# A change to a kernel

A Trainium2 kernel in raw Bass. Each change is traced through the code before it is run; then its result is given, and at the end why.

## The inputs

From the reference program:

~~~python
kernel_name = 'mk_perceiver_d2_seqx_r4_be4b20'
~~~

The reference program's inputs, by name, type and shape:

~~~text
x: float32 [1, 256, 512]
ctx_512: float32 [1, 4096, 128]
L0_xattn_Wq: float32 [512, 512]
L0_xattn_Wkv_expand: float32 [1024, 128]
L0_xattn_Wout: float32 [512, 512]
L0_attn_Wq: float32 [512, 512]
L0_attn_bq: float32 [512]
L0_attn_Wk: float32 [128, 512]
L0_attn_bk: float32 [128]
L0_attn_Wv: float32 [128, 512]
L0_attn_bv: float32 [128]
L0_attn_Wo: float32 [512, 512]
L0_attn_bo: float32 [512]
L0_attn_qn_w: float32 [32]
L0_attn_kn_w: float32 [32]
L0_attn_scale: float32 []
L0_ffn_router_w: float32 [32, 512]
L0_ffn_w_gate: float32 [32, 512, 192]
L0_ffn_w_up: float32 [32, 512, 192]
L0_ffn_w_down: float32 [32, 192, 512]
L1_xattn_Wq: float32 [2048, 512]
L1_xattn_w_kc_q: float32 [16, 128, 384]
L1_xattn_w_kc_kv: float32 [16, 128, 128]
L1_xattn_W_qr: float32 [16, 384, 64]
L1_xattn_W_kr: float32 [16, 128, 64]
L1_xattn_Wo: float32 [512, 2048]
L1_attn_W_in: float32 [512, 2320]
L1_attn_conv_w: float32 [4, 1280]
L1_attn_conv_b: float32 [1280]
L1_attn_dt_bias: float32 [16]
L1_attn_A_log: float32 [16]
L1_attn_D: float32 [16]
L1_attn_norm_scale: float32 [1024]
L1_attn_W_out: float32 [1024, 512]
L1_ffn_w_gate_up: float32 [2816, 512]
L1_ffn_w_down: float32 [512, 1408]
~~~

## The kernel

This version passes the check below. Parts that the changes do not touch are left out, as marked.

~~~python
from contextlib import ExitStack
import concourse.bass as bass
from concourse import mybir
P = 128
D = 512
KT = D // P
T = 256
NT = T // P
CD = 128
L = 4096
NH, HD = 16, 32
KVH = 4
# ... lines 13 to 17 left out
NE, TOPK, FI = 32, 8, 192
XH, XK, XQ, XR = 16, 128, 384, 64
# ... lines 20 to 22 left out
DI, DS, SH, HP, CONV = 1024, 128, 16, 64, 4
XBC = DI + 2 * DS
CT = XBC // P
IT = DI // P
DIN = DI + XBC + SH
FF = 1408
GT, DT, FT = 2 * FF // P, D // P, FF // P
# ... lines 30 to 33 left out
BLOCKS = KT * GT + FT * DT
BG = 8
# ... lines 36 to 44 left out
        self.engine, self.sem, self.n, self.base = engine, sem, 0, 0
# ... lines 46 to 49 left out
class Marks:
    def __init__(self, sem, **counts):
        self.sem, self.before, n = sem, {}, 0
        for name, count in counts.items():
            self.before[name] = n
            n += count
    def at(self, name, k):
        return self.before[name] + k
def perceiver(nc, a, out):
    ctx = ExitStack()
    with ctx:
        def sb(name, shape, dt=F32, at=ctx):
            return at.enter_context(nc.sbuf_tensor(name, shape, dt))
        def sem(name):
            return ctx.enter_context(nc.semaphore(name))
        PS = ctx.enter_context(nc.psum_tensor("PS", [P, 8, 512], F32))
        PSb = PS[:].rearrange("p b n -> p (b n)").bitcast(BF16).rearrange("p (b n) -> p b n", b=8)
        x = sb("x", [P, NT, D])
        xn = sb("xn", [P, NT, D])
        xnT = sb("xnT", [P, KT, T])
        ident = sb("ident", [P, P])
        ln_st = sb("ln_st", [P, NT, 6])
        ln_mv = sb("ln_mv", [P, NT, 2])
        ln_ve = sb("ln_ve", [P, NT])
        ln_rs = sb("ln_rs", [P, NT])
        mhalf = sb("mhalf", [P, NT])
        early = ExitStack()
        kvr = sb("kvr", [P, L // P, CD], F32, early)
# ... lines 78 to 83 stand in the diff
        wqA = A("wqA", [P, KT, D]); wkvA = A("wkvA", [P, 2 * D]); woA = A("woA", [P, KT, D])
        ctxT = A("ctxT", [P, T])
        kTA = A("kTA", [P, KT, T]); vA = A("vA", [P, NT, D]); qTA = A("qTA", [P, KT, T])
        maskA = A("maskA", [P, NT, T]); maskB = A("maskB", [P, NT, T])
        sm = A("sm", [P, 2, 4, 512]); pr = A("pr", [P, 2, 4, 512])
        mx = A("mx", [P, 8]); nmx = A("nmx", [P, 2, 8]); sums = A("sums", [P, NT, NH]); rec = A("rec", [P, NT, NH])
        PT = A("PT", [P, 4, 3, P])
        on = A("on", [P, NT, D]); oT = A("oT", [P, KT, T])
        wqkvB = A("wqkvB", [P, KT, QKV]); woB = A("woB", [P, KT, D])
        bqkv = A("bqkv", [P, QKV]); boB = A("boB", [P, D]); nw = A("nw", [P, NH + KVH, HD])
# ... lines 94 to 101 left out
        arena.close()
        arena = ExitStack()
# ... lines 104 to 113 left out
        arena.close()
        arena = ExitStack()
# ... lines 116 to 118 left out
        both = arena
        arena = ExitStack()
# ... lines 121 to 123 left out
        arena.close()
        arena = ExitStack()
# ... lines 126 to 128 left out
        kcv = A("kcv", [P, 2, CD]); woX = A("woX", [P, 2, D]); w3 = A("w3", [P, 2, D]); cT = A("cT", [P, 2, T])
        cmax = A("cmax", [P, NT, NCH]); nmX = A("nmX", [P, 2, NT]); csum = A("csum", [P, 2, NT, NCH]); recX = A("recX", [P, 2, NT])
        wrow1 = xn
        wrow2 = A("wrow2", [RB2, FF])
        wint1 = A("wint1", [RB1 // 2, 2, D], BF16); wint2 = A("wint2", [RB2, FF], BF16)
        rounding = A("rounding", [P, 2]); wmax, wscale, winv = (A(n, [RB1 // 2, 3]) for n in ("wmax", "wscale", "winv"))
        blocks = nc.dram_tensor("blocks", [BLOCKS * P, P], BF16)
        s_rows = nc.dram_tensor("s_rows", [2 * FF + D], F32)
        arena.close()
        both.close()
# ... lines 139 to 145 stand in the diff
        wout = A("wout", [P, IT, D])
        cw = A("cw", [P, CT, CONV]); cb = A("cb", [P, CT]); dtb = A("dtb", [P, SH]); alog = A("alog", [P, SH]); dskip = A("dskip", [P, SH])
        ns = A("ns", [P, IT])
        xp = A("xp", [P, CT, CONV - 1 + T]); cv = A("cv", [P, CT, T]); act_ = A("act_", [P, CT, T])
        zs = A("zs", [P, NT, DI]); xs = A("xs", [P, NT, DI]); xdt = A("xdt", [P, NT, DI]); y = A("y", [P, NT, DI])
        dtv = A("dtv", [P, NT, SH]); dta = A("dta", [P, NT, SH]); dte = A("dte", [P, NT, SH]); dts = A("dts", [P, NT, SH])
        dtq = A("dtq", [P, NT, SH]); dtp = A("dtp", [P, NT, SH]); av = A("av", [P, NT, SH])
        after = A("after", [P, P]); upto = A("upto", [P, T]); gm = A("gm", [P, 3 * P])
        ua = A("ua", [P, 2, 3, P]); ones = A("ones", [P, P]); decay = A("decay", [P, 2, 3 * P]); mh = A("mh", [P, 2, 3 * P])
        ss = A("ss", [P, NT]); yrs = A("yrs", [P, NT])
        yT = cv
        arena.close()
        arena = ExitStack()
# ... lines 159 to 163 left out
        arena.close()
        quant.close()
# ... lines 166 to 185 left out
        kvT_ps = sem("kvT_ps"); kvTH_ready = sem("kvTH_ready"); kvTL_ready = sem("kvTL_ready"); kvH_ready = sem("kvH_ready"); kvL_ready = sem("kvL_ready")
        qtab_in = sem("qtab_in")
        wqX_in, kcq_in, wr2_in, wo2_in = ([sem(f"{n}{b}") for b in range(2)] for n in ("wqX_in", "kcq_in", "wr2_in", "wo2_in"))
        p1_done = sem("p1_done"); p2_done = sem("p2_done"); p3_done = sem("p3_done"); p4_done = sem("p4_done")
        qh_ready = sem("qh_ready"); qm_ready = sem("qm_ready"); qb_ready = sem("qb_ready"); qr_ready = sem("qr_ready"); qp_ready = sem("qp_ready")
        qsH_ready = sem("qsH_ready"); rec_ready = sem("rec_ready"); qsL_ready = sem("qsL_ready")
        sX_ps = sem("sX_ps"); sX_out = sem("sX_out"); nm_ready = sem("nm_ready"); exp_done = sem("exp_done")
        t_done = sem("t_done"); pH_ready = sem("pH_ready"); pL_ready = sem("pL_ready"); v_done = sem("v_done")
        cT_ready = sem("cT_ready"); w3_ps = sem("w3_ps"); w3_ready = sem("w3_ready"); oX_ps = sem("oX_ps"); oX_added = sem("oX_added")
        csum_done = sem("csum_done")
# ... lines 196 to 213 stand in the diff
        def wait(eng, s, value):
            if not (isinstance(value, int) and value <= 0):
                eng.wait_ge(s, value)
        def pairs(eng, step, first=1):
            for i in range(first):
                for b in range(2):
                    step(2 * i + b, i, b)
            with eng.Fori(first, PAIRS // 2 - 1) as i:
                for b in range(2):
                    step(i * 2 + b, i, b)
            for b in range(2):
                step(PAIRS - 2 + b, PAIRS // 2 - 1, b)
        block = ctx.enter_context(nc.Block())
        def ctx_chunk(sp, c):
            rows = slice(c * CC * P, (c + 1) * CC * P)
# ... lines 229 to 232 left out
        def _(sp):
# ... lines 234 to 245 left out
            sp.dma_start(scB[:], a["scale"].partition_broadcast(P)).then_inc(smallB_in, 16)
# ... lines 247 to 255 left out
            def expert_weights(n, i, b):
                wait(sp, d_ready, n - 1)
                wait(sp, wL_ready, 2 * n - 2)
# ... lines 259 to 261 left out
            def token_weights(n, i, b):
                wait(sp, hw_ready, n - 1)
# ... lines 264 to 302 left out
            pairs(sp, head_loads, 2)
# ... lines 304 to 312 left out
            rows1 = blocks[0:KT * GT * P].rearrange("(k n p j) d -> n p j k d", k=KT, n=XH, j=2)
            rows2 = blocks[KT * GT * P:].rearrange("(m n p) d -> n p m d", m=FT, n=XH)
# ... lines 315 to 326 left out
            sp.dma_start(win[:], a["win"].rearrange("(k p) n -> p k n", p=P)).then_inc(win_in, 16)
# ... lines 328 to 334 left out
                if not last:
                    load_rows(n + 1)
            pairs(sp, out_loads)
            sp.wait_ge(x_done, 4)
            sp.dma_start(cw[:], a["cw"]).then_inc(ssm_in, 16)
            sp.dma_start(cb[:], a["cb"]).then_inc(ssm_in, 16)
            sp.dma_start(dtb[:], a["dtb"].partition_broadcast(P)).then_inc(ssm_in, 16)
            sp.dma_start(alog[:], a["alog"].partition_broadcast(P)).then_inc(ssm_in, 16)
            sp.dma_start(dskip[:], a["dskip"].partition_broadcast(P)).then_inc(ssm_in, 16)
# ... lines 344 to 355 stand in the diff
            sp.dma_start(out.rearrange("o (t p) d -> p (o t) d", p=P), x[:]).then_inc(stored, 16)
            sp.wait_ge(stored, 16)
        @block.gpsimd
        def _(pool):
            step = Chain(pool, pool_step)
            pool.memset(mhalf[:], -0.5).then_inc(consts_ready, 1)
            step(pool.memset(ident[:], 0.0))
            pool.affine_select(out=ident[:], in_=ident[:], compare_op=ALU.not_equal, fill=1.0, base=0,
                               pattern=[[-1, P]], channel_multiplier=1).then_inc(consts_ready, 1)
# ... lines 365 to 374 left out
            for c in range(L // P // CC):
# ... lines 376 to 386 left out
                ins = pool.tensor_tensor(dst, dst, crot[:], ALU.add)
                step(ins)
                pool.sem_inc(ctx_used, 1)
# ... lines 390 to 396 left out
            def pool_pair(n, i, b):
# ... lines 398 to 401 left out
                wait(pool, hL_ready, n)
                pool.tensor_tensor(hw[:], hu[:], wb[:, b], ALU.mult).then_inc(hw_ready, 1)
            split_down(0, 0, 0)
            pairs(pool, pool_pair)
            rstd(3)
            def round_rows(n, i, b):
# ... lines 408 to 411 left out
                pool.tensor_tensor(wrow1[0:RB1 // 2], wrow1[0:RB1 // 2], rounding[0:RB1 // 2].unsqueeze(2).broadcast_to([RB1 // 2, 2, D]), ALU.add)
                pool.tensor_tensor(wrow2[:], wrow2[:], rounding[0:RB2, 0:1].broadcast_to([RB2, FF]), ALU.add).then_inc(wrnd_ready, 1)
                pool.wait_ge(wrnd_ready, n + 1)
                wait(pool, wint_stored, n * 80)
# ... lines 416 to 418 left out
            pairs(pool, round_rows)
            rstd(4)
            step(pool.memset(after[:], 1.0))
            pool.affine_select(out=after[:], in_=after[:], compare_op=ALU.is_gt, fill=0.0, base=0, pattern=[[-1, P]],
                               channel_multiplier=1).then_inc(ssm_consts, 1)
            step(pool.memset(upto[:], 1.0))
            pool.affine_select(out=upto[:], in_=upto[:], compare_op=ALU.is_ge, fill=0.0, base=0, pattern=[[1, T]],
                               channel_multiplier=-1).then_inc(ssm_consts, 1)
            pool.tensor_copy(identb[:], ident[:]).then_inc(identb_ready, 1)
            step(pool.memset(ones[:], 1.0))
            step(pool.memset(xp[:, :, 0:CONV - 1], 0.0))
            pool.sem_inc(ssm_consts, 1)
            pool.wait_ge(ssm_dve.sem, ssm_dve.at("a", 1))
            pool.wait_ge(ssm_consts, 3)
            avh = av[:].transpose([0, 2, 1])
            def pool_ssm(n, i, b):
                wait(pool, d_ps, n - 1)
# ... lines 436 to 438 left out
            pairs(pool, pool_ssm)
            pool.wait_ge(ssm_act.sem, ssm_act.at("xs", NT))
            for t in range(NT):
                pool.tensor_tensor(y[:, t].rearrange("p (h c) -> p h c", c=HP), xs[:, t].rearrange("p (h c) -> p h c", c=HP),
                                   dskip[:].unsqueeze(2).broadcast_to([P, SH, HP]), ALU.mult).then_inc(skip_ready, 1)
# ... lines 444 to 450 left out
        def _(act):
            act.wait_ge(kvA_ps, 1)
            act.activation(kTA[:], PS[:, 0:2, :].rearrange("p b (h t) -> p (b h) t", t=T), ACT.Copy).then_inc(kvA_ready, 1)
            act.activation(vA[:], PS[:, 2:4, :], ACT.Copy).then_inc(kvA_ready, 1)
            for k in range(2):
                act.wait_ge(xnT_ps, k + 1)
                act.activation(xnT[:], PS[:, 0:2, :].rearrange("p b (h t) -> p (b h) t", t=T), ACT.Copy).then_inc(xnT_ready, 1)
                if k == 0:
                    act.wait_ge(q_ps, 1)
                    act.activation(qTA[:], PS[:, 4:6, :].rearrange("p b (h t) -> p (b h) t", t=T), ACT.Copy).then_inc(q_ready, 1)
                else:
# ... lines 462 to 464 left out
                    act.activation(qkT[:, 0:4, :], PS[:, 4:6, :].rearrange("p b (h t) -> p (b h) t", t=T), ACT.Copy).then_inc(qkT_ready, 1)
                    act.activation(qkT[:, 4, :], PS[:, 6, 0:T], ACT.Copy).then_inc(qkT_ready, 1)
                def exps(t):
                    act.wait_ge(max_ready, 4 * k + t + 1)
                    for j in range(4):
                        for q in range(NT):
                            ins = act.activation(pr[:, t % 2, j, q * T:(q + 1) * T], sm[:, t % 2, j, q * T:(q + 1) * T], ACT.Exp,
                                                 bias=nmx[:, t % 2, 2 * j + q:2 * j + q + 1], accum_out=sums[:, q, 4 * t + j:4 * t + j + 1])
                    ins.then_inc(p_ready, 1)
                exps(0)
                for t in range(4):
                    if t < 3:
                        exps(t + 1)
                    for j in (1, 3):
                        act.wait_ge(pT_ps, 16 * k + 4 * t + j + 1)
                        act.activation(PT[:, j], PS[:, 5, 0:3 * P].rearrange("p (b t) -> p b t", t=P), ACT.Copy).then_inc(pT_odd, 1)
                act.wait_ge(oT_ps, k + 1)
                act.activation(oT[:], PS[:, 0:2, :].rearrange("p b (h t) -> p (b h) t", t=T), ACT.Copy).then_inc(oT_ready, 1)
            act.wait_ge(xnT_ps, 3)
            src = PS[:, 0:2, :].rearrange("p b (h t) -> p (b h) t", t=T)
            act.activation(xnT[:], src, ACT.Copy).then_inc(xnT_ready, 1)
            act.wait_ge(xnT_ready, 3)
            act.activation(xH[:], xnT[:], ACT.Copy).then_inc(xH_ready, 1)
            def split_gate_up(n, i, b):
                act.wait_ge(raw_in[b], (i + 1) * 48)
                wait(act, gu_done, n - 1)
                act.activation(gH[:, b].rearrange("p k m n -> p (k m n)"), rawG[:, b], ACT.Copy).then_inc(wH_ready, 1)
                act.activation(uH[:, b].rearrange("p k m n -> p (k m n)"), rawU[:, b], ACT.Copy).then_inc(wH_ready, 1)
                wait(act, down_done, n - 1)
                act.activation(dH[:, b].rearrange("p m n -> p (m n)"), rawD[:, b], ACT.Copy).then_inc(dH_ready, 1)
            def act_pair(n, i, b):
# ... lines 496 to 498 left out
                wait(act, hu_ready, n)
                act.activation(sg[:], PS[:, 3 * b:3 * b + 3, 0:T], ACT.Silu).then_inc(sg_ready, 1)
                act.wait_ge(hw_ready, n + 1)
                wait(act, down_done, n - 1)
                act.activation(hH[:, b], hw[:], ACT.Copy).then_inc(hH_ready, 1)
            split_gate_up(0, 0, 0)
            act.wait_ge(lmax_ready, 1)
            for t in range(NT):
                ins = act.activation(ex[:, t], PS[:, 6, t * NE:(t + 1) * NE], ACT.Exp, bias=lmx[:, t:t + 1])
            ins.then_inc(ex_ready, 1)
            act.wait_ge(wT_ps, 1)
            act.activation(wT[:], PS[0:NE, 7, 0:T], ACT.Copy).then_inc(wT_ready, 1)
            pairs(act, act_pair)
            act.wait_ge(x_done, 3)
            act.activation(kvH[:], kvr[:], ACT.Copy).then_inc(kvH_ready, 1)
            for c in range(NCH):
                act.wait_ge(kvT_ps, c + 1)
                act.activation(kvTH[:, c * CH:(c + 1) * CH], PS[:, c % 4, :], ACT.Copy).then_inc(kvTH_ready, 1)
            act.wait_ge(xnT_ps, 4)
            act.activation(xnT[:], PS[:, 4:6, :].rearrange("p b (h t) -> p (b h) t", t=T), ACT.Copy).then_inc(xnT_ready, 1)
            def act_head(n, i, b):
                if not (isinstance(n, int) and n + 1 >= XH):
                    act.wait_ge(p1_done, n + 2)
                    wait(act, p2_done, n)
                    act.activation(qh[:, 1 - b], PS[:, 1 - b, 0:T], ACT.Copy).then_inc(qh_ready, 1)
                if not (isinstance(n, int) and n < 2):
                    low_rank(n - 2)
            def low_rank(n):
                act.wait_ge(p3_done, n + 1)
                wait(act, p4_done, n)
                act.activation(qr[:], PS[0:XR, 6, 0:T], ACT.Copy).then_inc(qr_ready, 1)
                act.wait_ge(p4_done, n + 1)
                act.activation(qp[:, n], PS[:, 7, 0:T], ACT.Copy).then_inc(qp_ready, 1)
            act.wait_ge(p1_done, 1)
            act.activation(qh[:, 0], PS[:, 0, 0:T], ACT.Copy).then_inc(qh_ready, 1)
            pairs(act, act_head, 2)
            low_rank(XH - 2)
            low_rank(XH - 1)
            def stage_query(n, b):
                act.activation(qsH[:, b], qp[:, n], ACT.Copy).then_inc(qsH_ready, 1)
            def exps_of(n, b, c):
                for q in range(NT):
                    at = sp_[:, q, c * CH:(c + 1) * CH]
                    ins = act.activation(at, at, ACT.Exp, bias=nmX[:, b, q:q + 1], accum_out=csum[:, b, q, c:c + 1])
                ins.then_inc(exp_done, 1)
            def context_out(n, b):
                act.wait_ge(v_done, n * NCH + NCH)
                act.activation(cT[:, b], PS[:, 6, 0:T], ACT.Copy).then_inc(cT_ready, 1)
            def act_scores(n, i, b):
                act.wait_ge(nm_ready, n + 1)
                wait(act, csum_done, n - 1)
                exps_of(n, b, 0)
                for c in range(NCH):
# ... lines 552 to 554 left out
                    wait(act, v_done, n * NCH + (c - 1))
                    act.activation(pH[:, c % 2], PS[:, 2 + 2 * (c % 2):4 + 2 * (c % 2), :].rearrange("p k (h t) -> p (k h) t", t=T),
                                   ACT.Copy).then_inc(pH_ready, 1)
                    if c == 0 and not (isinstance(n, int) and n == 0):
                        context_out(n - 1, 1 - b)
                    if c == 4:
                        act.wait_ge(w3_ps, n + 1)
                        act.activation(w3[:, b], PS[:, 7, :], ACT.Copy).then_inc(w3_ready, 1)
                    if c == 5 and not (isinstance(n, int) and n + 2 >= XH):
                        stage_query(n + 2, b)
            act.wait_ge(qp_ready, XH)
            for b in range(2):
                stage_query(b, b)
            pairs(act, act_scores)
            context_out(XH - 1, 1)
# ... lines 570 to 587 stand in the diff
            def act_ssm(n, i, b):
                act.wait_ge(d_ps, n + 1)
                wait(act, mh_ready, n - 1)
                act.activation(decay[:, b], PS[:, 6 + b, 0:3 * P], ACT.Exp).then_inc(decay_ready, 1)
            pairs(act, act_ssm)
            act.wait_ge(late_dve.sem, late_dve.at("y", 1))
            for t in range(NT):
                ins = act.activation(xdt[:, t], y[:, t], ACT.Square, accum_out=ss[:, t:t + 1])
            ins.then_inc(late_act.sem, 1)
            for m in range(IT):
                act.wait_ge(late_pe.sem, late_pe.at("yT", m // 4 + 1))
                act.activation(yT[:, m], PS[:, 4 + m // 2, (m % 2) * T:(m % 2 + 1) * T], ACT.Copy, scale=ns[:, m:m + 1]).then_inc(late_act.sem, 1)
            act.wait_ge(late_dve.sem, late_dve.at("xr", NT))
            act.activation(xq[:], xr[:], ACT.Copy, bias=-ROUND).then_inc(late_act.sem, 1)
            act.wait_ge(late_pe.sem, late_pe.at("xqT", 1))
            act.activation(xqT[:], PSb[:, 0, :].rearrange("p (k t) -> p k t", t=T), ACT.Copy).then_inc(late_act.sem, 1)
            for n in range(4 * NT):
# ... lines 605 to 607 left out
                act.activation(sgF[:, n % 2], gs[:, n % 2], ACT.Silu, scale=sx[:, n // 4:n // 4 + 1]).then_inc(late_act.sem, 1)
            for t in range(NT):
                act.wait_ge(hr_ready, t + 1)
                act.activation(hq[:, t], hr[:, t], ACT.Copy, bias=-ROUND).then_inc(late_act.sem, 1)
            for g in range(3):
                k = 4 if g < 2 else 3
                act.wait_ge(late_pe.sem, late_pe.at("hqT", g + 1))
                act.activation(hqT[:, 4 * g:4 * g + k], PSb[:, 4 + g, 0:k * T].rearrange("p (k t) -> p k t", t=T), ACT.Copy).then_inc(late_act.sem, 1)
        @block.vector
        def _(dve):
            step = Chain(dve, dve_step)
            def layer_norm(k):
# ... lines 620 to 622 left out
                step(dve.tensor_scalar(ln_ve[:], ln_mv[:, :, 1], LN_EPS, None, ALU.add))
                dve.sem_inc(ln_var, 1)
# ... lines 625 to 628 left out
            def attention(k, scale, mask, head_major):
                def masked(t):
                    dve.wait_ge(s_ps, 4 * k + t + 1)
                    step(dve.scalar_tensor_tensor(sm[:, t % 2], PS[:, 0:4, :], scale,
                                                  mask[:].rearrange("p q t -> p (q t)").unsqueeze(1).broadcast_to([P, 4, 512]),
                                                  ALU.mult, ALU.add))
                    dve.sem_inc(s_masked, 1)
                    step(dve.tensor_reduce(mx[:], sm[:, t % 2].rearrange("p j (q t) -> p (j q) t", q=NT), AX.X, ALU.max))
                    step(dve.tensor_scalar(nmx[:, t % 2], mx[:], -1.0, None, ALU.mult))
                    dve.sem_inc(max_ready, 1)
# ... lines 639 to 655 left out
                for q in range(NT):
                    step(dve.tensor_tensor(x[:, q, :], x[:, q, :], PS[:, 2 + q, :], ALU.add))
                dve.sem_inc(x_done, 1)
# ... lines 659 to 664 left out
            for q in range(NT):
                step(dve.tensor_tensor(x[:, q, :], x[:, q, :], boB[:], ALU.add))
            dve.wait_ge(qkv_ps, 1)
            NQK = NH + KVH
            for q in range(NT):
                step(dve.tensor_tensor(qkv[:, q, :], PS[:, 2 * q:2 * q + 2, :].rearrange("p b n -> p (b n)")[:, 0:QKV], bqkv[:], ALU.add))
            for q in range(NT):
                src = qkv[:, q, 0:NQK * HD]
                tmp = qk[:, q].rearrange("p h d -> p (h d)")
                step(dve.tensor_tensor(tmp, src, src, ALU.mult))
                step(dve.tensor_reduce(ms[:, q, :], qk[:, q], AX.X, ALU.add))
            step(dve.tensor_scalar(ms[:], ms[:], 1.0 / HD, RMS_EPS, ALU.mult, ALU.add))
            dve.sem_inc(msq, 1)
            dve.wait_ge(rms_ready, 1)
            step(dve.reciprocal(ms[:], ms[:]))
            for q in range(NT):
                src = qkv[:, q, 0:NQK * HD].rearrange("p (h d) -> p h d", d=HD)
                step(dve.tensor_tensor(src, src, ms[:, q, :].unsqueeze(2).broadcast_to([P, NQK, HD]), ALU.mult))
                step(dve.tensor_tensor(src, src, nw[:], ALU.mult))
                even, odd = (src.rearrange("p h (i two) -> p h i two", two=2)[:, :, :, e] for e in range(2))
# ... lines 685 to 687 left out
                dve.tensor_tensor(r[0], even, c, ALU.mult).then_inc(dve_step, 1)
                dve.tensor_tensor(r[1], odd, s, ALU.mult).then_inc(dve_step, 1)
                dve.tensor_tensor(r[2], even, s, ALU.mult).then_inc(dve_step, 1)
                step.n += 3
                step(dve.tensor_tensor(r[3], odd, c, ALU.mult))
                dve.tensor_tensor(deven, r[0], r[1], ALU.subtract).then_inc(dve_step, 1)
                step.n += 1
                step(dve.tensor_tensor(dodd, r[2], r[3], ALU.add))
                dve.sem_inc(qk_ready, 1)
# ... lines 697 to 699 left out
            step(dve.tensor_tensor(xL[:], xnT[:], xH[:].bitcast(F32), ALU.subtract))
            dve.sem_inc(xL_ready, 1)
# ... lines 702 to 706 left out
            def dve_pair(n, i, b):
# ... lines 708 to 710 left out
                wait(dve, hw_ready, n)
# ... lines 712 to 719 left out
            dve.sem_inc(lmax_ready, 1)
# ... lines 721 to 725 left out
            step(dve.tensor_reduce(wsum[:], rest[:], AX.X, ALU.add))
            step(dve.reciprocal(wsum[:], wsum[:]))
            step(dve.tensor_tensor(wt[:], rest[:], wsum[:].unsqueeze(2).broadcast_to([P, NT, NE]), ALU.mult))
            dve.sem_inc(wt_ready, 1)
            pairs(dve, dve_pair)
            dve.wait_ge(down_done, PAIRS)
            for t in range(NT):
                step(dve.tensor_tensor(x[:, t, :], x[:, t, :], PS[:, 6 + t, :], ALU.add))
            dve.sem_inc(x_done, 1)
# ... lines 735 to 742 left out
            def dve_head(n, i, b):
                dve.wait_ge(p2_done, n + 1)
                wait(dve, qb_ready, n)
# ... lines 746 to 750 left out
                wait(dve, p3_done, n - 1)
                dve.tensor_tensor(qb[:, b], qm1[:], qm2[:], ALU.add).then_inc(qb_ready, 1)
            pairs(dve, dve_head, 2)
# ... lines 754 to 764 left out
            def add_out(n, b, q):
                dve.wait_ge(oX_ps, n * NT + (q + 1))
                dve.wait_ge(rec_ready, n + 1)
                wait(dve, oX_added, n * NT + q)
                dve.scalar_tensor_tensor(x[:, q, :], PS[:, 7, :], recX[:, b, q:q + 1], x[:, q, :], ALU.mult, ALU.add).then_inc(oX_added, 1)
            def dve_scores(n, i, b):
                last = isinstance(n, int) and n + 1 >= XH
                for c in range(NCH):
# ... lines 773 to 787 left out
                    if c == 3:
                        dve.wait_ge(wmax_ready, n + 1)
                        wait(dve, wint_stored, n * 80)
# ... lines 791 to 795 left out
                dve.tensor_reduce(recX[:, b], csum[:, b], AX.X, ALU.add).then_inc(csum_done, 1)
# ... lines 797 to 806 left out
            pairs(dve, dve_scores)
# ... lines 808 to 810 left out
            dve.wait_ge(oX_added, NT * XH)
            dve.sem_inc(x_done, 1)
            dve.wait_ge(wint_ready, XH)
            layer_norm(4)
            def row_scales(scale, inverse, src):
                step(dve.tensor_reduce(scale, src, AX.X, ALU.max, apply_absolute_value=True))
                step(dve.tensor_scalar(scale, scale, 1.0 / QMAX, QEPS, ALU.mult, ALU.max))
                step(dve.reciprocal(inverse, scale))
            def turned_weights(n, b):
# ... lines 820 to 831 stand in the diff
            step(dve.scalar_tensor_tensor(dta[:], dtv[:], -1.0, dtv[:], ALU.mult, ALU.max))
            dve.sem_inc(ssm_dve.sem, 1)
            dve.wait_ge(ssm_act.sem, ssm_act.at("dte", 2))
            step(dve.tensor_scalar(dts[:], dte[:], 2.0, None, ALU.add))
            step(dve.reciprocal(dts[:], dts[:]))
            step(dve.tensor_tensor(dts[:], dte[:], dts[:], ALU.mult))
            step(dve.tensor_tensor(dtq[:], dts[:], dts[:], ALU.mult))
            step(dve.tensor_scalar(dtp[:], dtq[:], 1.0 / 15, 1.0 / 13, ALU.mult, ALU.add))
            for k in (11, 9, 7, 5, 3, 1):
                step(dve.tensor_tensor(dtp[:], dtp[:], dtq[:], ALU.mult))
                step(dve.tensor_scalar(dtp[:], dtp[:], 1.0 / k, None, ALU.add))
            step(dve.scalar_tensor_tensor(dtp[:], dts[:], 2.0, dtp[:], ALU.mult, ALU.mult))
# ... lines 844 to 849 stand in the diff
            step(dve.tensor_tensor(gm[:, T:], PS[:, 1, T:T + P], upto[:, 0:P], ALU.mult))
            for t in range(NT):
                dve.wait_ge(ssm_act.sem, ssm_act.at("xs", t + 1))
                dve.tensor_tensor(xdt[:, t].rearrange("p (h c) -> p h c", c=HP), xs[:, t].rearrange("p (h c) -> p h c", c=HP),
                                  dtv[:, t].unsqueeze(2).broadcast_to([P, SH, HP]), ALU.mult).then_inc(ssm_dve.sem, 1)
            def dve_ssm(n, i, b):
                dve.wait_ge(decay_ready, n + 1)
                wait(dve, y_ps, n - 1)
                dve.tensor_tensor(mh[:, b], decay[:, b], gm[:], ALU.mult).then_inc(mh_ready, 1)
                turned_weights(n, b)
            pairs(dve, dve_ssm)
            dve.wait_ge(wqT_ps, SH + 1)
# ... lines 862 to 868 stand in the diff
            dve.sem_inc(late_dve.sem, 1)
            dve.wait_ge(late_act.sem, late_act.at("ss", 1))
            step(dve.tensor_scalar(ss[:], ss[:], 1.0 / DI, LN_EPS, ALU.mult, ALU.add))
            dve.sem_inc(late_dve.sem, 1)
            dve.wait_ge(yrs_ready, 1)
            dve.wait_ge(late_pe.sem, late_pe.at("yo", 1))
            for t in range(NT):
                step(dve.scalar_tensor_tensor(x[:, t, :], PS[:, t, :], yrs[:, t:t + 1], x[:, t, :], ALU.mult, ALU.add))
            dve.sem_inc(x_done, 1)
            layer_norm(5)
            dve.wait_ge(xn_ready, 6 * NT)
            for t in range(NT):
                row_scales(sx[:, t:t + 1], sxi[:, t:t + 1], xn[:, t, :])
                dve.tensor_scalar(xr[:, t, :], xn[:, t, :], sxi[:, t:t + 1], ROUND, ALU.mult, ALU.add).then_inc(late_dve.sem, 1)
# ... lines 883 to 893 left out
            for t in range(NT):
                dve.wait_ge(hF_ready, 4 * (t + 1))
                row_scales(hs[:, t:t + 1], hsi[:, t:t + 1], hF[:, t])
                dve.tensor_scalar(hr[:, t], hF[:, t], hsi[:, t:t + 1], ROUND, ALU.mult, ALU.add).then_inc(hr_ready, 1)
            dve.wait_ge(late_pe.sem, late_pe.at("oF", 1))
            for t in range(NT):
                step(dve.tensor_tensor(of[:, t], PS[:, t, :], swb[:, GT * P:], ALU.mult))
                step(dve.scalar_tensor_tensor(x[:, t, :], of[:, t], hs[:, t:t + 1], x[:, t, :], ALU.mult, ALU.add))
            dve.sem_inc(x_done, 1)
        @block.tensor
        def _(pe):
            def transpose_tiles(src, bank, done):
                for kt in range(KT):
                    for t in range(NT):
                        at = (kt % 2) * T + t * P
                        mm = pe.transpose(PS[:, bank + kt // 2, at:at + P], src[:, t, kt * P:(kt + 1) * P], ident[:])
                mm.then_inc(done, 1)
            def attention(k, q, kk, v, col, wo, wo_in):
# ... lines 912 to 930 left out
                for t in range(4):
# ... lines 932 to 934 left out
                    for j in range(4):
# ... lines 936 to 938 left out
                        for b, (i, kt) in enumerate(((0, 0), (1, 0), (1, 1))):
                            mm = pe.transpose(PS[:, 4 + j % 2, b * P:(b + 1) * P], pr[:, t % 2, j, i * T + kt * P:i * T + (kt + 1) * P], ident[:])
# ... lines 941 to 949 left out
                for i in range(NT):
                    for kt in range(KT):
                        mm = pe.matmul(PS[:, 2 + i, :], oT[:, kt, i * P:(i + 1) * P], wo[:, kt, :], start=(kt == 0), stop=(kt == KT - 1))
# ... lines 953 to 966 left out
            for m in range(KT):
                for kt in range(KT):
                    mm = pe.matmul(PS[:, 4 + m // 2, (m % 2) * T:(m % 2 + 1) * T], wqA[:, kt, m * P:(m + 1) * P], xnT[:, kt, :],
                                   start=(kt == 0), stop=(kt == KT - 1))
# ... lines 971 to 973 left out
            attention(0, lambda t, j: qTA[32 * j:32 * j + 32, t, :], lambda t, j: kTA[32 * j:32 * j + 32, t, :],
                      lambda t, j, kt: vA[:, kt, (4 * t + j) * HD:(4 * t + j + 1) * HD], lambda t, j: (4 * t + j) * HD, woA, woA_in)
# ... lines 976 to 979 left out
            for i in range(NT):
                for half, n in ((0, 512), (1, QKV - 512)):
                    for kt in range(KT):
                        mm = pe.matmul(PS[:, 2 * i + half, 0:n], xnT[:, kt, i * P:(i + 1) * P], wqkvB[:, kt, half * 512:half * 512 + n],
                                       start=(kt == 0), stop=(kt == KT - 1))
# ... lines 985 to 992 left out
            attention(1, lambda t, j: qkT[32 * j:32 * j + 32, t, :], lambda t, j: qkT[32 * j:32 * j + 32, 4, :],
                      lambda t, j, kt: qkv[:, kt, (NH + KVH + j) * HD:(NH + KVH + j + 1) * HD], lambda t, j: (4 * j + t) * HD, woB, woB_in)
# ... lines 995 to 998 left out
            for t in range(NT):
                for kt in range(KT):
                    mm = pe.matmul(PS[:, 6, t * NE:(t + 1) * NE], xnT[:, kt, t * P:(t + 1) * P], wr[:, kt, :], start=(kt == 0), stop=(kt == KT - 1))
# ... lines 1002 to 1007 left out
            def gate_up(n, i, b):
                pe.wait_ge(wL_ready, n * 2 + 2)
                wait(pe, hu_ready, n - 1)
                for m in range(3):
                    for j, (hi, lo) in enumerate(((gH, gL), (uH, uL))):
                        for kt in range(KT):
                            for c, (w, v) in enumerate(((hi, xH), (hi, xL), (lo, xH))):
                                mm = pe.matmul(PS[:, 3 * b + m, j * T:(j + 1) * T], w[:, b, kt, m, :], v[:, kt, :],
                                               start=(kt == 0 and c == 0), stop=(kt == KT - 1 and c == 2))
# ... lines 1017 to 1033 left out
            pairs(pe, pe_pair)
# ... lines 1035 to 1045 left out
            def p1(n, i, b):
                pe.wait_ge(wqX_in[b], (i + 1) * 16)
                wait(pe, qh_ready, n - 1)
                for kt in range(KT):
                    mm = pe.matmul(PS[:, b, 0:T], wqX[:, b, kt, :], xnT[:, kt, :], start=(kt == 0), stop=(kt == KT - 1))
                mm.then_inc(p1_done, 1)
            def p2(n, i, b):
                pe.wait_ge(kcq_in[b], (i + 1) * 16)
                pe.wait_ge(qh_ready, n + 1)
                wait(pe, qm_ready, n - 1)
# ... lines 1056 to 1059 left out
            def p3(n, i, b):
                pe.wait_ge(wr2_in[b], (i + 1) * 32)
                pe.wait_ge(qb_ready, n + 1)
                wait(pe, qr_ready, n)
# ... lines 1064 to 1066 left out
            def p4(n, i, b):
                pe.wait_ge(qr_ready, n + 1)
                wait(pe, qp_ready, n)
# ... lines 1070 to 1080 left out
            pairs(pe, pe_head, 2)
# ... lines 1082 to 1084 left out
            def scores(n, b, c):
                if c == 0:
                    pe.wait_ge(qsL_ready, n + 1)
                for q in range(NT):
                    wait(pe, sX_out, n * (NT * NCH) + (NT * c + q - 1))
# ... lines 1090 to 1092 left out
            def turn(n, c):
                pe.wait_ge(exp_done, n * NCH + (c + 1))
                wait(pe, pL_ready, n * NCH + (c - 1))
# ... lines 1096 to 1100 left out
            def weigh(n, c):
                pe.wait_ge(pL_ready, n * NCH + (c + 1))
                if c == 0:
                    wait(pe, cT_ready, n)
# ... lines 1105 to 1109 left out
            def out_weights(n, i, b):
                pe.wait_ge(wo2_in[b], (i + 1) * 32)
                wait(pe, oX_added, n * NT - 2)
# ... lines 1113 to 1137 left out
            pe.wait_ge(kvL_ready, 1)
            for c in range(NCH):
                scores(0, 0, c)
            turn(0, 0)
            pairs(pe, pe_scores)
            head_out(XH - 2, 0, 1, XH)
            pe.wait_ge(oX_added, (XH - 1) * NT)
            head_out(XH - 1, 1, 0, XH)
            head_out(XH - 1, 1, 1, XH)
            pe.wait_ge(xn_ready, 5 * NT)
# ... lines 1148 to 1153 stand in the diff
                                   start=(kt == 0), stop=(kt == KT - 1))
# ... lines 1155 to 1173 stand in the diff
                for m in range(IT):
# ... lines 1175 to 1181 stand in the diff
            pe.wait_ge(ssm_consts, 2)
            Y = PS[:, 0:4, :].rearrange("p (l b) (h c) -> p l (b h) c", l=NT, c=HP)
            xdth = xdt[:].rearrange("p t (h c) -> p t h c", c=HP)
            def log_decay(n, i, b):
                pe.wait_ge(ua_ready, n + 1)
                wait(pe, decay_ready, n - 1)
                pe.matmul(PS[:, 6 + b, 0:T], ua[:, b, 0, :], upto[:], start=True, stop=False)
                pe.matmul(PS[:, 6 + b, P:T], ua[:, b, 2, :], upto[:, 0:P], start=False, stop=True)
                pe.matmul(PS[:, 6 + b, T:T + P], ua[:, b, 1, :], upto[:, 0:P], start=True, stop=True).then_inc(d_ps, 1)
            def ssm_out(n, i, b):
                pe.wait_ge(mh_ready, n + 1)
                pe.matmul(Y[:, 0, n, :], mh[:, b, 0:P], xdth[:, 0, n, :], start=True, stop=True)
                pe.matmul(Y[:, 1, n, :], mh[:, b, P:T], xdth[:, 0, n, :], start=True, stop=False)
                pe.matmul(Y[:, 1, n, :], mh[:, b, T:], xdth[:, 1, n, :], start=False, stop=True).then_inc(y_ps, 1)
            def pe_ssm(n, i, b):
# ... lines 1197 to 1213 stand in the diff
                for t in range(NT):
                    mm = pe.transpose(PS[:, 4 + m // 2, (m % 2) * T + t * P:(m % 2) * T + (t + 1) * P], y[:, t, m * P:(m + 1) * P], ident[:])
                if m % 4 == 3:
                    mm.then_inc(late_pe.sem, 1)
            pe.wait_ge(wout_in, 16)
            for m in range(IT):
                pe.wait_ge(late_act.sem, late_act.at("yT", m + 1))
                for t in range(NT):
                    mm = pe.matmul(PS[:, t, :], yT[:, m, t * P:(t + 1) * P], wout[:, m, :], start=(m == 0), stop=(m == IT - 1))
            mm.then_inc(late_pe.sem, 1)
            pe.wait_ge(late_act.sem, late_act.at("xq", 1))
            for m in range(KT):
                for t in range(NT):
                    mm = pe.transpose(PSb[:, 0, m * T + t * P:m * T + (t + 1) * P], xq[:, t, m * P:(m + 1) * P], identb[:])
            mm.then_inc(late_pe.sem, 1)
            pe.wait_ge(late_act.sem, late_act.at("xqT", 1))
            for n in range(4 * NT):
# ... lines 1231 to 1233 left out
                for j in range(2):
                    for kt in range(KT):
                        mm = pe.matmul(PS[:, 2 + 2 * (n % 2) + j, 0:FC], xqT[:, kt, t * P:(t + 1) * P], w1T[:, kt, j * FF + c * FC:j * FF + (c + 1) * FC],
                                       start=(kt == 0), stop=(kt == KT - 1))
# ... lines 1238 to 1240 left out
            for m in range(FT):
                for t in range(NT):
                    mm = pe.transpose(PSb[:, 4 + m // 4, (m % 4) * T + t * P:(m % 4) * T + (t + 1) * P], hq[:, t, m * P:(m + 1) * P], identb[:])
# ... lines 1244 to 1256 left out
def layouts(i):
# ... lines 1258 to 1276 left out
    return {
# ... lines 1278 to 1281 left out
        "bo": c(i["L0_attn_bo"]), "qn": c(i["L0_attn_qn_w"]), "kn": c(i["L0_attn_kn_w"]), "scale": c(i["L0_attn_scale"].reshape(1)),
# ... lines 1283 to 1287 left out
        "win": c(i["L1_attn_W_in"]), "cw": c(i["L1_attn_conv_w"].T.reshape(CT, P, CONV).transpose(1, 0, 2)),
        "cb": c(i["L1_attn_conv_b"].reshape(CT, P).T), "dtb": c(i["L1_attn_dt_bias"]), "alog": c(i["L1_attn_A_log"]),
# ... lines 1290 to 1307 left out
~~~

## The check

Each version is built for the chip and then run in the instruction-level simulator with its race detector on. The run must end, and the outputs must be finite and agree with the reference within bounds. A version can fail by a data race, a semaphore race, a deadlock, NaN or inf, wrong values, a read of memory that it has not written, or a refusal by the build. The simulator fills memory that was never written with NaN and refuses most reads of bytes that still belong to an earlier tile.

## Change 1, to the kernel above

~~~diff
--- before.py
+++ after.py
@@ -78,6 +78,9 @@
         xH = sb("xH", [P, KT, T], F32R, early)
         xL = sb("xL", [P, KT, T], F32R, early)
         early.close()
+        early = ExitStack()
+        wblk = sb("wblk", [P, BLOCKS, P], BF16, early)
+        early.close()
         win = sb("win", [P, KT, DIN])
         arena = ExitStack()
         A = lambda n, s, d=F32: sb(n, s, d, arena)
@@ -139,7 +142,6 @@
         arena = ExitStack()
         wturned = A("wturned", [P, BLOCKS * P], BF16)
         w1T = wturned[:, 0:KT * GT * P].rearrange("p (k n) -> p k n", k=KT); w2T = wturned[:, KT * GT * P:].rearrange("p (k n) -> p k n", k=FT)
-        wblk = A("wblk", [P, 2, BG, P], BF16)
         identb = A("identb", [P, P], BF16)
         quant = arena
         arena = ExitStack()
@@ -196,18 +198,18 @@
         win_in = sem("win_in"); wout_in = sem("wout_in"); ssm_in = sem("ssm_in")
         wrow_in = sem("wrow_in"); wmax_ready = sem("wmax_ready"); wscale_ready = sem("wscale_ready"); winv_ready = sem("winv_ready")
         wdiv_ready = sem("wdiv_ready"); wrnd_ready = sem("wrnd_ready"); wint_ready = sem("wint_ready"); wint_stored = sem("wint_stored")
-        wblk_in = [sem("wblk_in0"), sem("wblk_in1")]; wqT_ps = sem("wqT_ps"); wqT_ready = sem("wqT_ready")
+        wblk_in = sem("wblk_in"); wqT_ps = sem("wqT_ps"); wqT_ready = sem("wqT_ready")
         swb_in = sem("swb_in")
-        ssm_consts = sem("ssm_consts"); identb_ready = sem("identb_ready")
+        ssm_consts = sem("ssm_consts"); xp_ready = sem("xp_ready"); zs_ready = sem("zs_ready"); identb_ready = sem("identb_ready")
         ua_ready = sem("ua_ready"); d_ps = sem("d_ps"); decay_ready = sem("decay_ready"); mh_ready = sem("mh_ready"); y_ps = sem("y_ps")
         skip_ready = sem("skip_ready"); yrs_ready = sem("yrs_ready")
         gs_ready = sem("gs_ready"); us_ready = sem("us_ready"); hF_ready = sem("hF_ready")
         hr_ready = sem("hr_ready")
         x_done = sem("x_done"); stored = sem("stored")
         dve_step = sem("dve_step"); pool_step = sem("pool_step")
-        ssm_pe = Marks(sem("ssm_pe"), xbc=CT // 2, dt=1, z=NT, xsT=NT, g=1)
-        ssm_act = Marks(sem("ssm_act"), xp=CT // 2, zs=NT, silu=CT, dte=2, xs=NT)
-        ssm_dve = Marks(sem("ssm_dve"), cv=CT, dta=1, a=1, xdt=NT)
+        ssm_pe = Marks(sem("ssm_pe"), dt=1, xbc=CT // 2, z=NT, xsT=NT, g=1)
+        ssm_act = Marks(sem("ssm_act"), dte=2, tap=CT, silu=CT, xs=NT)
+        ssm_dve = Marks(sem("ssm_dve"), dta=1, a=1, cv=CT, xdt=NT)
         late_pe = Marks(sem("late_pe"), yT=2, yo=1, xqT=1, guF=4 * NT, hqT=3, oF=1)
         late_act = Marks(sem("late_act"), ss=1, yT=IT, xq=1, xqT=1, sgF=4 * NT, hq=NT, hqT=3)
         late_dve = Marks(sem("late_dve"), y=1, ms=1, xr=NT)
@@ -344,12 +346,10 @@
             sp.dma_start(ns[:], a["ns"]).then_inc(ssm_in, 16)
             sp.dma_start(wout[:], a["wout"].rearrange("(k p) n -> p k n", p=P)).then_inc(wout_in, 16)
             sp.wait_ge(wint_stored, 80 * XH)
-            def load_blocks(n, i, b):
-                wait(sp, wqT_ps, n - 1)
-                sp.dma_start(wblk[:, b], blocks[0:XH * BG * P].rearrange("(n e p) d -> n p e d", n=XH, e=BG)[n]).then_inc(wblk_in[b], 16)
-            pairs(sp, load_blocks)
-            sp.wait_ge(wqT_ps, SH - 1)
-            sp.dma_start(wblk[:, 0, 0:BLOCKS - SH * BG], blocks[SH * BG * P:].rearrange("(e p) d -> p e d", p=P)).then_inc(wblk_in[0], 16)
+            sp.wait_ge(ssm_pe.sem, ssm_pe.at("z", NT))
+            for part in range(4):
+                e = slice(part * BLOCKS // 4, (part + 1) * BLOCKS // 4)
+                sp.dma_start(wblk[:, e], blocks[:].rearrange("(e p) d -> p e d", p=P)[:, e]).then_inc(wblk_in, 16)
             sp.wait_ge(x_done, 5)
             sp.dma_start(swb[:], s_rows[:].partition_broadcast(P)).then_inc(swb_in, 16)
             sp.wait_ge(x_done, 6)
@@ -570,18 +570,23 @@
             act.wait_ge(xnT_ps, 5)
             act.activation(xnT[:], PS[:, 4:6, :].rearrange("p b (h t) -> p (b h) t", t=T), ACT.Copy).then_inc(xnT_ready, 1)
             act.wait_ge(ssm_consts, 3)
+            act.wait_ge(ssm_in, 96)
+            act.wait_ge(ssm_dve.sem, ssm_dve.at("dta", 1))
+            act.activation(dte[:], dta[:], ACT.Exp, scale=-1.0).then_inc(ssm_act.sem, 1)
+            act.activation(alog[:], alog[:], ACT.Exp).then_inc(ssm_act.sem, 1)
             for m in range(CT // 2):
                 act.wait_ge(ssm_pe.sem, ssm_pe.at("xbc", m + 1))
-                act.activation(xp[:, 2 * m:2 * m + 2, CONV - 1:], PS[:, m, :].rearrange("p (c t) -> p c t", t=T), ACT.Copy).then_inc(ssm_act.sem, 1)
-            for t in range(NT):
-                act.wait_ge(ssm_pe.sem, ssm_pe.at("z", t + 1))
-                act.activation(zs[:, t], (PS[:, 6:8, :] if t == 0 else PS[:, 0:2, :]).rearrange("p b n -> p (b n)"), ACT.Silu).then_inc(ssm_act.sem, 1)
+                act.activation(xp[:, 2 * m:2 * m + 2, CONV - 1:], PS[:, m, :].rearrange("p (c t) -> p c t", t=T), ACT.Copy).then_inc(xp_ready, 1)
+                act.wait_ge(xp_ready, m + 1)
+                for c in (2 * m, 2 * m + 1):
+                    act.activation(cv[:, c], xp[:, c, 0:T], ACT.Identity, bias=cb[:, c:c + 1], scale=cw[:, c, 0:1]).then_inc(ssm_act.sem, 1)
             for m in range(CT):
                 act.wait_ge(ssm_dve.sem, ssm_dve.at("cv", m + 1))
                 act.activation(act_[:, m], cv[:, m], ACT.Silu).then_inc(ssm_act.sem, 1)
-            act.wait_ge(ssm_dve.sem, ssm_dve.at("dta", 1))
-            act.activation(dte[:], dta[:], ACT.Exp, scale=-1.0).then_inc(ssm_act.sem, 1)
-            act.activation(alog[:], alog[:], ACT.Exp).then_inc(ssm_act.sem, 1)
+                if m in (3, 5):
+                    t = (m - 3) // 2
+                    act.wait_ge(ssm_pe.sem, ssm_pe.at("z", t + 1))
+                    act.activation(zs[:, t], (PS[:, 6:8, :] if t == 0 else PS[:, 0:2, :]).rearrange("p b n -> p (b n)"), ACT.Silu).then_inc(zs_ready, 1)
             for t in range(NT):
                 act.wait_ge(ssm_pe.sem, ssm_pe.at("xsT", t + 1))
                 act.activation(xs[:, t], PS[:, 2 + 2 * t:4 + 2 * t, :].rearrange("p b n -> p (b n)"), ACT.Copy).then_inc(ssm_act.sem, 1)
@@ -820,12 +825,6 @@
                 dve.wait_ge(wqT_ps, n + 1)
                 dve.tensor_copy(wturned[:, 0:SH * BG * P].rearrange("p (n d) -> p n d", n=SH)[:, n], PSb[:, 4 + b, :]).then_inc(wqT_ready, 1)
             dve.wait_ge(ssm_in, 96)
-            for m in range(CT):
-                dve.wait_ge(ssm_act.sem, ssm_act.at("xp", m // 2 + 1))
-                step(dve.tensor_scalar(cv[:, m], xp[:, m, 0:T], cw[:, m, 0:1], cb[:, m:m + 1], ALU.mult, ALU.add))
-                for k in range(1, CONV):
-                    step(dve.scalar_tensor_tensor(cv[:, m], xp[:, m, k:k + T], cw[:, m, k:k + 1], cv[:, m], ALU.mult, ALU.add))
-                dve.sem_inc(ssm_dve.sem, 1)
             dve.wait_ge(ssm_pe.sem, ssm_pe.at("dt", 1))
             step(dve.tensor_tensor(dtv[:], PS[:, 5, 0:NT * SH].rearrange("p (t h) -> p t h", h=SH),
                                    dtb[:].unsqueeze(1).broadcast_to([P, NT, SH]), ALU.add))
@@ -844,6 +843,17 @@
             step(dve.scalar_tensor_tensor(dtv[:], dtv[:], 0.0, dtp[:], ALU.max, ALU.add))
             step(dve.scalar_tensor_tensor(av[:], dtv[:], -1.0, alog[:].unsqueeze(1).broadcast_to([P, NT, SH]), ALU.mult, ALU.mult))
             dve.sem_inc(ssm_dve.sem, 1)
+            for m in range(0, CT, 2):
+                for k in range(1, CONV):
+                    for c in (m, m + 1):
+                        if k == 1:
+                            dve.wait_ge(ssm_act.sem, ssm_act.at("tap", c + 1))
+                        ins = dve.scalar_tensor_tensor(cv[:, c], xp[:, c, k:k + T], cw[:, c, k:k + 1], cv[:, c], ALU.mult, ALU.add)
+                        if c == m:
+                            ins.then_inc(dve_step, 1)
+                            step.n += 1
+                    step(ins)
+                dve.sem_inc(ssm_dve.sem, 2)
             dve.wait_ge(ssm_pe.sem, ssm_pe.at("g", 1))
             dve.wait_ge(ssm_consts, 2)
             step(dve.tensor_tensor(gm[:, 0:T], PS[:, 1, 0:T], upto[:], ALU.mult))
@@ -862,7 +872,7 @@
             dve.tensor_copy(wturned[:, SH * BG * P:], PSb[:, 4, 0:(BLOCKS - SH * BG) * P]).then_inc(wqT_ready, 1)
             dve.wait_ge(y_ps, SH)
             dve.wait_ge(skip_ready, NT)
-            dve.wait_ge(ssm_act.sem, ssm_act.at("zs", NT))
+            dve.wait_ge(zs_ready, NT)
             for t in range(NT):
                 step(dve.tensor_tensor(y[:, t], y[:, t], PS[:, 2 * t:2 * t + 2, :].rearrange("p b n -> p (b n)"), ALU.add))
                 step(dve.tensor_tensor(y[:, t], y[:, t], zs[:, t], ALU.mult))
@@ -1148,6 +1158,10 @@
             transpose_tiles(xn, 4, xnT_ps)
             pe.wait_ge(xnT_ready, 5)
             pe.wait_ge(win_in, 16)
+            for t in range(NT):
+                for kt in range(KT):
+                    mm = pe.matmul(PS[:, 5, t * SH:(t + 1) * SH], xnT[:, kt, t * P:(t + 1) * P], win[:, kt, DI + XBC:DIN], start=(kt == 0), stop=(kt == KT - 1))
+            mm.then_inc(ssm_pe.sem, 1)
             for m in range(CT):
                 for kt in range(KT):
                     mm = pe.matmul(PS[:, m // 2, (m % 2) * T:(m % 2 + 1) * T], win[:, kt, DI + m * P:DI + (m + 1) * P], xnT[:, kt, :],
@@ -1155,19 +1169,14 @@
                 if m % 2:
                     mm.then_inc(ssm_pe.sem, 1)
             for t in range(NT):
-                for kt in range(KT):
-                    mm = pe.matmul(PS[:, 5, t * SH:(t + 1) * SH], xnT[:, kt, t * P:(t + 1) * P], win[:, kt, DI + XBC:DIN], start=(kt == 0), stop=(kt == KT - 1))
-            mm.then_inc(ssm_pe.sem, 1)
-            for t in range(NT):
                 if t:
-                    pe.wait_ge(ssm_act.sem, ssm_act.at("xp", 1))
-                    pe.wait_ge(ssm_act.sem, ssm_act.at("xp", 2))
+                    pe.wait_ge(xp_ready, 2)
                 for half in range(2):
                     for kt in range(KT):
                         mm = pe.matmul(PS[:, (6 if t == 0 else 0) + half, :], xnT[:, kt, t * P:(t + 1) * P], win[:, kt, half * 512:(half + 1) * 512],
                                        start=(kt == 0), stop=(kt == KT - 1))
                 mm.then_inc(ssm_pe.sem, 1)
-            pe.wait_ge(ssm_act.sem, ssm_act.at("xp", CT // 2))
+            pe.wait_ge(xp_ready, CT // 2)
             pe.wait_ge(ssm_act.sem, ssm_act.at("silu", IT))
             pe.wait_ge(ssm_dve.sem, ssm_dve.at("a", 1))
             for t in range(NT):
@@ -1175,7 +1184,7 @@
                     mm = pe.transpose(PS[:, 2 + 2 * t + m // 4, (m % 4) * P:(m % 4 + 1) * P], act_[:, m, t * P:(t + 1) * P], ident[:])
                 mm.then_inc(ssm_pe.sem, 1)
             pe.wait_ge(ssm_act.sem, ssm_act.at("silu", CT))
-            pe.wait_ge(ssm_act.sem, ssm_act.at("zs", NT))
+            pe.wait_ge(zs_ready, NT)
             pe.matmul(PS[:, 1, 0:T], act_[:, IT, 0:P], act_[:, IT + 1, :], start=True, stop=True)
             pe.matmul(PS[:, 1, T:T + P], act_[:, IT, P:T], act_[:, IT + 1, P:T], start=True, stop=True).then_inc(ssm_pe.sem, 1)
             pe.wait_ge(ssm_dve.sem, ssm_dve.at("xdt", NT))
@@ -1197,17 +1206,17 @@
                 if not (isinstance(n, int) and n == SH - 1):
                     log_decay(n + 1, i + b, 1 - b)
                 ssm_out(n, i, b)
-                turn_blocks(n, i + 1, b, BG)
-            def turn_blocks(n, times, b, count):
-                pe.wait_ge(wblk_in[b], times * 16)
+                turn_blocks(n, wblk[:, 0:SH * BG].rearrange("p (n e) d -> p n e d", n=SH)[:, n], b, BG)
+            def turn_blocks(n, src, b, count):
                 wait(pe, wqT_ready, n - 1)
                 for m in range(count):
-                    mm = pe.transpose(PSb[:, 4 + b, m * P:(m + 1) * P], wblk[:, b, m, :], identb[:])
+                    mm = pe.transpose(PSb[:, 4 + b, m * P:(m + 1) * P], src[:, m, :], identb[:])
                 mm.then_inc(wqT_ps, 1)
             pe.wait_ge(identb_ready, 1)
             log_decay(0, 0, 0)
+            pe.wait_ge(wblk_in, 64)
             pairs(pe, pe_ssm)
-            turn_blocks(SH, SH // 2 + 1, 0, BLOCKS - SH * BG)
+            turn_blocks(SH, wblk[:, SH * BG:], 0, BLOCKS - SH * BG)
             pe.wait_ge(wqT_ready, SH + 1)
             pe.wait_ge(late_dve.sem, late_dve.at("y", 1))
             for m in range(IT):
~~~

### Trace

1. Hunks in order.
 - Allocation: `wblk` leaves the quant arena (`[P, 2, BG, P]`) and becomes `[P, BLOCKS, P]` BF16 in a second `early` stack, opened and closed before `win`.
 - Semaphores and marks: `wblk_in` becomes one semaphore, `xp_ready` and `zs_ready` are new, and the marks of `ssm_pe`, `ssm_act`, `ssm_dve` are reordered.
 - SP: the paced block loads become four DMAs behind `ssm_pe.at("z", NT)`.
 - ACT: `dte` and `alog` move first. Each `xp` copy is followed by two Identity taps into `cv`. The `zs` copies sit inside the silu loop.
 - DVE: the convolution moves behind `av`, starts at k=1 and runs in channel pairs; the y part waits on `zs_ready`.
 - PE: dt matmuls (bank 5) go before xbc (banks 0-4), waits move to `xp_ready`/`zs_ready`, and `turn_blocks` takes a source AP.

2. Space and overlap of `wblk`. BLOCKS = 4*22 + 11*4 = 132, so 132*128*2 = 33792 bytes per partition. `win` is 4*2320*4 = 37120 bytes and starts at the same base, since `early.close()` releases the space just before it. `wblk` therefore lies wholly inside `win`. The peak does not grow, and the quant arena loses 4096 bytes.

3. Can the `wblk` DMAs overwrite `win` while it is being read? Its readers are the dt, xbc and z matmuls. The marks give dt=1, xbc=2..6, z=7..8, so `sp.wait_ge(ssm_pe.sem, ssm_pe.at("z", NT))` waits for 8. PE increments in that order: once after dt, five times at odd m, twice after z. The Trainium skill's tensor engine page says matmuls start and complete in program order, so 8 means every `win` read has ended. The load of `win` is ordered ahead through `pe.wait_ge(win_in, 16)`. The source `blocks` is covered by `sp.wait_ge(wint_stored, 80 * XH)`.

4. The four parts: 0:33, 33:66, 66:99, 99:132, complete and disjoint. All share `wblk_in`, and the only wait is the full sum, `pe.wait_ge(wblk_in, 64)`. The DMA page of the Trainium skill warns about partial counts on a shared semaphore; no partial count is used here. The old order `(n e p)` matches `(e p)` with e = 8n + m.

5. Who else is moved by the 4096 bytes? `identb` and all of the SSM arena drop, and so does the arena that follows it before `quant.close()`. The danger would be a wint store DMA still reading `wint1`/`wint2` while the SSM loads, issued on `x_done` 4, write there. SSM arena end, in bytes from the quant base: 34048 for `wturned` and `identb`, 16384 `wout`, 424 small inputs, 10360 `xp`, 20480 `cv` and `act_`, 32768 for `zs, xs, xdt, y`, 896 for seven dt buffers, 3072 for `after, upto, gm`, and 9728 for `ua, ones, decay, mh`, giving 128160. The exact place of `wint1` depends on allocations left out (lines 116-128). The top of the SSM arena only recedes, and nothing printed shows a new overlap. PE, DVE and Pool use of the older arena ends before `xn_ready` for layer norm 4.

6. PE banks in the new order. dt writes `PS[:, 5, ...]`, where the transposes of `xn` stood (banks 4, 5). `pe.wait_ge(xnT_ready, 5)` says ACT has read them. In bank 5 the second group's start follows the end of the first, so clearing the bits harms nothing. DVE then reads bank 5 while PE writes banks 0-4: different banks. z for t=0 uses 6, 7; z for t=1 uses 0, 1 behind `pe.wait_ge(xp_ready, 2)`, that is after copies m=0 and 1. The xs transposes use 2-5: banks 2-4 are released by `xp_ready` 5, bank 5 by `ssm_dve.at("a", 1)` = 2.

7. Is bank 1 free for g, and are 6, 7 free for `log_decay`? Both had z results, read by the two silus that increment `zs_ready`. PE waits `zs_ready` NT = 2 ahead of g, and `log_decay` is later on the same queue.

8. ACT start: does the early `alog` exponential read before its load? `act.wait_ge(ssm_in, 96)` covers six DMAs (cw, cb, dtb, alog, dskip, ns), 6*16 = 96, the whole total. `dte` waits for `ssm_dve` 1, which DVE gives after `ssm_pe` 1. DVE waits for `dte` 2 = 2, and only those two ACT increments come first. This crossing has no cycle: dt matmul, dta, dte/alog, av.

9. ACT taps. Trip m=0: wait `ssm_pe` 2, copy into xp channels 0, 1, `xp_ready` 1, then `act.wait_ge(xp_ready, m + 1)` closes the same-engine read-after-write. Taps raise `ssm_act` to 3 and 4. Middle m=2: `ssm_pe` 4, `xp_ready` 3, taps 7 and 8. Last m=4: `ssm_pe` 6, taps 11 and 12. The first three columns of `xp` come from Pool's memset, covered by `ssm_consts` 3. `Identity` with a `[P, 1]` scale and bias computes cw*x + cb, the removed DVE expression; the ScalarE page allows pointer operands for both and lists identity as filler in the sets.

10. DVE convolution. Channel c waits `at("tap", c + 1)` = c + 3, equal to the tap's value: 3 for c=0, 12 for c=9. For each k the first instruction increments `dve_step` with `step.n += 1`, the second goes through `step(ins)`. The Chain body is left out, but the rotary code pairs `step.n += 3` with three increments the same way. Step k+1 reads `cv` only after both writes of step k are waited for. Does the skipping increment break ACT's waits? `dve.sem_inc(ssm_dve.sem, 2)` takes 2 to 4, 6, 8, 10, 12; silu m waits m + 3: 3 and 4 pass at 4, 11 and 12 at 12. Both channels of a pair are complete at that point, so no wait passes too early.

11. Silu loop. Silu raises `ssm_act` to 13..22. After m=3, t=0 waits `ssm_pe` 7; after m=5, t=1 waits 8. PE reaches 8 with only `xp_ready` 2, already given. PE's `at("silu", IT)` = 20 and `at("silu", CT)` = 22 agree; xs gives 23 and 24. `xsT` is 9, 10 and g is 11, in PE's issue order. DVE reaches its wait for g after all `cv` work, so no cycle forms.

12. Later users. Pool waits `ssm_dve.at("a", 1)` = 2, after `av`, then reads it. `xdt` is 13, 14. DVE reads `zs` behind `zs_ready` 2, the completion of both writers.

13. `turn_blocks`. n=0 reads blocks 0-7 into bank 4, n=7 reads 56-63 into bank 5, n=15 reads 120-127, and the tail reads `wblk[:, SH * BG:]`, 4 blocks, into bank 4. `wait(pe, wqT_ready, n - 1)` guards the bank two trips back; the tail waits 15. The runtime index now sits in the transpose's data operand, inside one partition row; `Y[:, 0, n, :]` and `xdth[:, 0, n, :]` already put such an index in PE operands, though not shown in a stationary one. That leaves a small build risk, on which the Trainium skill does not say anything. With the load pacing gone, nothing overwrites `wblk` afterwards.

14. Weighing. No ordering, count, bank or value fault is found. The riskiest new access is the write of `wblk` over `win`, closed by the wait for `ssm_pe.at("z", NT)` = 8. What remains is the unseen layout of step 5 and the runtime stationary operand of step 13. The forecast is a pass.

Verdict before the run: it passes the check (chance of passing: 87 in 100).

### Result

The version passed the check.

## Why change 1 passed

A near version failed with a data race:

~~~text
PsumBankConflict: PSUM bank conflict (core 0): PE WRITE(PS) and the earlier Activation READ(PS) both use PSUM bank 1, partitions 0-31, and nothing orders them: the earlier instruction is Activation instruction #672 and engine PE is only synchronized with Activation instructions through #669.
Prior Instruction I-1431 : ACT Activation wait:S[ssm_pe]>=3 out=[dt.float32@xp_set+521:[[2590, 128], [259, 2], [1, 256]]] in=[dt.float32@PS_set+512:[[4096, 128], [1, 512]], 0, 1, 0] func=ActivationFunctionType.Copy  update:S[xp_ready]++1
[cut]
~~~

From that version to this one:

~~~diff
--- before.py
+++ after.py
@@ -1171,5 +1171,5 @@
             for t in range(NT):
                 if t:
-                    pe.wait_ge(xp_ready, 1)
+                    pe.wait_ge(xp_ready, 2)
                 for half in range(2):
                     for kt in range(KT):
~~~

The easiest place to break is the second z product. For t=1 PE writes banks 0 and 1, which still hold the xbc results for m=0 and m=1 until ACT copies them into `xp`. Those copies now count on `xp_ready`, one increment each, so `pe.wait_ge(xp_ready, 2)` waits for both reads.

The near version waits for 1, which covers only the bank 0 copy. Its message names the rest: a PE write against an Activation read of `PS` at offset 512, which is bank 1. The read waits for `ssm_pe>=3` (dt=1 plus two xbc pairs) and updates `xp_ready`, so it is the m=1 copy. PE is synchronized through Activation #669 and the read is #672. The two taps between the copies fit that gap. The PE instruction is not named; likely it is a z matmul for t=1 with half=1.

The rule is in the message: two engines on one bank and quadrant need an order. The PSUM page of the Trainium skill says the same of the chip.

The other large risk, `wblk` lying over `win`, is closed by SP's wait for `ssm_pe.at("z", NT)` = 8, which comes after the last read of `win`. The moved convolution holds because `dve.sem_inc(ssm_dve.sem, 2)` follows the final `step(ins)` of each pair.

The trace in hindsight. The forecast was right. Step 6 decided it for the near version's bank: it ties z for t=1 to `xp_ready` 2, "after copies m=0 and 1". Step 3 closes the `win` overlap.

Step 5 is false in one total, "giving 128160": it leaves out `ss` and `yrs`, 8 bytes each, so the bare sizes in its list should sum to 128176. The conclusion does not depend on it.

Step 5 also rested on left-out allocations for the place of `wint1`, and step 10 on the left-out Chain body. The pass settles for this check that the build accepts the runtime index of step 13 in the transposed operand, and that no race was found over the shifted arena. It says nothing of a chip run.

To carry over. When copies out of PSUM move to a semaphore of their own, count for each reused bank which copy's increment frees it, and check that the reusing engine waits for the last of them.
